# A change to a kernel

A Trainium2 kernel in raw Bass. Each change is traced through the code before it is run; then its result is given, and at the end why.

## The inputs

The reference program's inputs, by name, type and shape:

~~~text
dense_ctx: float32 [512, 16]
ids: int32 [512, 39]
tbl_0: float32 [1000, 16]
tbl_1: float32 [12500, 16]
tbl_2: float32 [1000, 16]
tbl_3: float32 [12500, 16]
tbl_4: float32 [12500, 16]
tbl_5: float32 [12500, 16]
tbl_6: float32 [125000, 16]
tbl_7: float32 [1250, 16]
tbl_8: float32 [125000, 16]
tbl_9: float32 [12500, 16]
tbl_10: float32 [1250, 16]
tbl_11: float32 [12500, 16]
tbl_12: float32 [125000, 16]
tbl_13: float32 [12500, 16]
tbl_14: float32 [1000, 16]
tbl_15: float32 [125000, 16]
tbl_16: float32 [125000, 16]
tbl_17: float32 [1000, 16]
tbl_18: float32 [1250, 16]
tbl_19: float32 [1250, 16]
tbl_20: float32 [125000, 16]
tbl_21: float32 [1000, 16]
tbl_22: float32 [125000, 16]
tbl_23: float32 [12500, 16]
tbl_24: float32 [125000, 16]
tbl_25: float32 [12500, 16]
tbl_26: float32 [1250, 16]
tbl_27: float32 [12500, 16]
tbl_28: float32 [12500, 16]
tbl_29: float32 [1000, 16]
tbl_30: float32 [1000, 16]
tbl_31: float32 [12500, 16]
tbl_32: float32 [125000, 16]
tbl_33: float32 [1000, 16]
tbl_34: float32 [1000, 16]
tbl_35: float32 [12500, 16]
tbl_36: float32 [1250, 16]
tbl_37: float32 [12500, 16]
tbl_38: float32 [125000, 16]
W_top1: float32 [272, 512]
b_top1: float32 [512]
W_top2: float32 [512, 256]
b_top2: float32 [256]
W_top3: float32 [256, 1]
L0_rec_W0: float32 [1521, 128]
L0_rec_W1: float32 [4992, 128]
~~~

## The kernel

This version passes the check below.

~~~python
from contextlib import ExitStack
import concourse.bass as bass
from concourse import mybir
F32 = mybir.dt.float32
F32R = mybir.dt.float32r
BF16 = mybir.dt.bfloat16
I32 = mybir.dt.int32
ALU = mybir.AluOpType
ACT = mybir.ActivationFunctionType
P = 128
B, NF, D, O = 512, 39, 16, 128
CTX, H1, H2 = 16, 512, 256
TILE = 128
TILES = B // TILE
PAIRS = NF * (NF + 1) // 2
KT = -(-PAIRS // P)
REM = PAIRS - (KT - 1) * P
LEAP = 32
R = 3 * NF
COLS = 512
GROUPS = TILE * D // COLS
GB = COLS // D
BB = P // D
SUB = GB // BB
MX = NF + 1
SELS = KT + 1
GS = TILES * GROUPS
M1, M2 = H1 // P, H2 // P
STEP = KT
BACK = STEP - 1
ROWS0 = 2 * NF
TURNED = R + BACK
WIN = BACK + NF + 2 * STEP
EARLY = 32
CHUNKS = 4
NR = 6
NH = 3
NL = 2
NE = 2
CH = GS * CHUNKS
def tiles_of(i):
    return (0,) if i == 0 else (2 * i - 1, 2 * i)
def right_index(c):
    return c // CHUNKS * (CHUNKS - 1) + max(c % CHUNKS - 1, 0)
def right_chunk(rc):
    return rc // (CHUNKS - 1) * CHUNKS + 1 + rc % (CHUNKS - 1)
def turns_first(q):
    return q % GROUPS == GROUPS - 1 and q < GS - 1
L2_SHARE = 6
def layer2_part(c):
    t, i = c // (GROUPS * CHUNKS) - 1, c % (GROUPS * CHUNKS) - (CHUNKS + 1)
    if t < 0 or t == TILES - 1 or i < 0:
        return None
    m0 = i * L2_SHARE
    return (t, m0, min(m0 + L2_SHARE, NF)) if m0 < NF else None
def mlp_tile(q):
    return q // GROUPS - 1 if q % GROUPS == GROUPS - 1 and q >= GROUPS else None
def turn_entries():
    tile = [[("tile", t, b) for b in range(4)] for t in range(TILES)]
    group = [[("e", q, 0)] + [("z", q, j) for j in range(SUB)] for q in range(GS)]
    out = tile[0]
    for q in range(GS):
        out = out + (tile[q // GROUPS + 1] if turns_first(q) else []) + (group[q - 1] if q else [])
    return out + group[GS - 1]
def field(m):
    return (m - BACK) % NF
def cin_tower(nc, A, out):
    ctx = ExitStack()
    with ctx:
        def sb(name, shape, dt=F32):
            return ctx.enter_context(nc.sbuf_tensor(name, shape, dt))
        def sem(name):
            return ctx.enter_context(nc.semaphore(name))
        def windows(ap, offset, *dims):
            return bass.AP(ap.tensor, ap.offset + offset, [ap.ap[0]] + [list(d) for d in dims])
        ident = sb("ident", [P, P])
        sel = sb("sel", [NF, SELS, P], BF16)
        pick = sb("pick", [NF, WIN], BF16)
        own = sb("own", [P, BB])
        onehot = sb("onehot", [P, SELS, WIN], BF16)
        wr = sb("wr", [R, KT, 2, O], F32R)
        w1 = sb("w1", [P, NF, O])
        wt1 = sb("wt1", [P, 2, H1])
        wt1_ctx = sb("wt1_ctx", [CTX, H1])
        wt2 = sb("wt2", [P, M1, H2])
        wt3 = sb("wt3", [P, M2])
        b1 = sb("b1", [P, M1])
        b2 = sb("b2", [P, M2])
        ctx_t = sb("ctx_t", [CTX, B])
        ids = sb("ids", [P, TILES, NF], I32)
        emb = sb("emb", [P, NE, NF * D])
        ext = sb("ext", [P, D, TURNED])
        turned = [sb(f"turned{p}", [TURNED, GROUPS, COLS]) for p in range(2)]
        left = [sb(f"left{p}", [R, COLS]) for p in range(NL)]
        prod0 = [sb(f"prod0{p}", [ROWS0, COLS]) for p in range(2)]
        right_all = sb("right", [P, NR * 2, COLS])
        right = [right_all[:, 2 * p:2 * p + 2, :] for p in range(NR)]
        prod_hi_all = sb("prod_hi", [P, NH * 2, COLS], F32R)
        prod_hi = [prod_hi_all[:, 2 * p:2 * p + 2, :] for p in range(NH)]
        prod_lo_all = sb("prod_lo", [P, NH * 2, COLS], F32R)
        prod_lo = [prod_lo_all[:, 2 * p:2 * p + 2, :] for p in range(NH)]
        x1t_sb = [sb(f"x1t_sb{p}", [P, COLS]) for p in range(2)]
        x1_sb = [sb(f"x1_sb{p}", [P, SUB, O]) for p in range(2)]
        diag = [sb(f"diag{p}", [P, SUB, BB, MX]) for p in range(2)]
        z_sb = [sb(f"z_sb{p}", [P, MX, TILE]) for p in range(2)]
        r2_sb = sb("r2_sb", [P, TILE])
        h1_sb = sb("h1_sb", [P, M1, TILE])
        h2_sb = sb("h2_sb", [P, M2, TILE])
        y_sb = sb("y_sb", [1, B])
        from_ctx = sb("from_ctx", [P, M1, B])
        h1_sum = sb("h1_sum", [P, M1, TILE])
        warm = sb("warm", [1, 1])
        spare = right_all[:, :, :].rearrange("p a b -> p (a b)")
        spare_hi = prod_hi_all[:, :, :].rearrange("p a b -> p (a b)")
        spare_lo = prod_lo_all[:, :, :].rearrange("p a b -> p (a b)")
        w0 = spare[:, 0:KT * O]
        w0_mirror = spare[:, KT * O:2 * KT * O]
        w0_parts = spare_hi[:, 0:2 * KT * O].rearrange("p (k h o) -> p k h o", h=2, o=O)
        place = [spare_lo[:, p * STEP * R:(p + 1) * STEP * R] for p in range(3)]
        bank = [ctx.enter_context(nc.psum_tensor(f"bank{n}", [P, 512], F32)) for n in range(8)]
        ps_x = bank[0:2]
        ps_turn = bank[2:5]
        ps_mlp = bank[5]
        ps_left = bank[6:8]
        ps_place = bank[0:7]
        ps_onehot = bank[7]
        ps_last1 = [bank[n][:, 0:TILE] for n in (6, 7, 0, 1)]
        ps_last2 = bank[2:2 + M2]
        ps_last_y = bank[4]
        turn_order = turn_entries()
        def turn_bank(*entry):
            return ps_turn[turn_order.index(entry) % 3]
        def x_bank(q):
            return ps_x[q % 2]
        s_ids = sem("s_ids")
        s_sel = sem("s_sel")
        s_ident = sem("s_ident")
        s_w0 = sem("s_w0")
        s_w1 = sem("s_w1")
        s_ctx_in = sem("s_ctx_in")
        s_wt = sem("s_wt")
        s_ps_onehot = sem("s_ps_onehot")
        s_onehot = sem("s_onehot")
        s_w0_sum = sem("s_w0_sum")
        s_w0_hi = sem("s_w0_hi")
        s_w0_lo = sem("s_w0_lo")
        s_twice = sem("s_twice")
        s_place = sem("s_place")
        s_placed = sem("s_placed")
        s_wr_a = sem("s_wr_a")
        s_wr_d = sem("s_wr_d")
        s_own = sem("s_own")
        s_ones = sem("s_ones")
        s_gather_early = [sem(f"s_gather_early{t}") for t in range(TILES)]
        s_gather = [sem(f"s_gather{t}") for t in range(TILES)]
        s_ext = sem("s_ext")
        s_turn = sem("s_turn")
        s_turned_a = sem("s_turned_a")
        s_turned_d = sem("s_turned_d")
        s_left_in = [sem(f"s_left_in{p}") for p in range(NL)]
        s_right_in = [sem(f"s_right_in{p}") for p in range(NR)]
        s_left_ps = sem("s_left_ps")
        s_prod = sem("s_prod")
        s_hi = sem("s_hi")
        s_lo = sem("s_lo")
        s_l1 = sem("s_l1")
        s_x1t = sem("s_x1t")
        s_xt = sem("s_xt")
        s_x1 = sem("s_x1")
        s_m = sem("s_m")
        s_diag = sem("s_diag")
        s_z = sem("s_z")
        s_z_sb = sem("s_z_sb")
        s_r2 = sem("s_r2")
        s_r2_sb = sem("s_r2_sb")
        s_ctx = sem("s_ctx")
        s_from_ctx = sem("s_from_ctx")
        s_h1_sum = sem("s_h1_sum")
        s_h1 = sem("s_h1")
        s_h1_sb = sem("s_h1_sb")
        s_h2 = sem("s_h2")
        s_h2_sb = sem("s_h2_sb")
        s_y = sem("s_y")
        s_y_sb = sem("s_y_sb")
        s_out = sem("s_out")
        block = ctx.enter_context(nc.Block())
        @block.sync
        def _(sp):
            sp.dma_start(ids[:, :, :], A["ids"].rearrange("(t p) f -> p t f", p=P)).then_inc(s_ids, 16)
            sp.dma_start(sel[:, :, :], A["sel"][0:NF, :, :].bitcast(BF16)).then_inc(s_sel, 16)
            for j0, j1, f0 in ((0, BACK, NF - BACK), (BACK, BACK + NF, 0), (BACK + NF, WIN, 0)):
                sp.dma_start(pick[:, j0:j1], A["sel_m"][0:NF, f0:f0 + j1 - j0].bitcast(BF16)).then_inc(s_sel, 16)
            sp.dma_start(w0, A["w0"].rearrange("p k o -> p (k o)")).then_inc(s_w0, 16)
            sp.dma_start(w0_mirror, A["w0_mirror"].rearrange("p k o -> p (k o)")).then_inc(s_w0, 16)
            sp.dma_start(ident[:, :], A["ident"]).then_inc(s_ident, 16)
            sp.dma_start(wt1_ctx[:, :], A["wt1_ctx"]).then_inc(s_ctx_in, 16)
            sp.dma_start(ctx_t[:, :], A["ctx_t"]).then_inc(s_ctx_in, 16)
            sp.dma_start(b1[:, :], A["b1"]).then_inc(s_ctx_in, 16)
            sp.dma_start(w1[:, :, :], A["w1"]).then_inc(s_w1, 16)
            sp.dma_start(wt1[:, :, :], A["wt1"]).then_inc(s_wt, 16)
            sp.dma_start(wt2[:, :, :], A["wt2"]).then_inc(s_wt, 16)
            sp.dma_start(wt3[:, :], A["wt3"]).then_inc(s_wt, 16)
            sp.dma_start(b2[:, :], A["b2"]).then_inc(s_wt, 16)
            def load_left(q):
                t, g = divmod(q, GROUPS)
                if q >= NL:
                    sp.wait_ge(s_left_ps, q - NL + 1)
                for i in range(3):
                    sp.dma_start(left[q % NL][i * NF:(i + 1) * NF, :],
                                 turned[t % 2][BACK + STEP * i:BACK + STEP * i + NF, g, :],
                                 ).then_inc(s_left_in[q % NL], 16)
            def load_right(c):
                q, i = divmod(c, CHUNKS)
                t, g = divmod(q, GROUPS)
                rc = right_index(c)
                if rc >= NR:
                    sp.wait_ge(s_lo, right_chunk(rc - NR) + 1)
                for n, k in enumerate(tiles_of(i)):
                    sp.dma_start(right[rc % NR][0:R, n, :], turned[t % 2][k:k + R, g, :]).then_inc(s_right_in[rc % NR], 16)
            for q in range(GS):
                if q % GROUPS == 0:
                    sp.wait_ge(s_turned_a, 2 * (q // GROUPS + 1))
                    sp.wait_ge(s_turned_d, 2 * (q // GROUPS + 1))
                load_left(q)
                for i in range(1, CHUNKS):
                    load_right(q * CHUNKS + i)
            sp.wait_ge(s_y_sb, TILES)
            sp.dma_start(out.rearrange("b o -> o b"), y_sb[:, :]).then_inc(s_out, 16)
            sp.wait_ge(s_out, 16)
        @block.gpsimd
        def _(pool):
            pool.wait_ge(s_ids, 16)
            for t in range(TILES):
                if t >= NE:
                    pool.wait_ge(s_ext, 3 * (t - NE + 1))
                for f in range(NF):
                    nc.gpsimd.indirect_dma_start(
                        out=emb[:, t % NE, f * D:(f + 1) * D], out_offset=None, in_=A[f"tbl_{f}"],
                        in_offset=bass.IndirectOffsetOnAxis(ap=ids[:, t, f:f + 1], axis=0),
                    ).then_inc(s_gather_early[t] if f < EARLY else s_gather[t], 16)
        def take_turned(copy, t, b):
            return copy(turned[t % 2][:, :, :].rearrange("r g (j d b) -> r d (g j) b", d=D, b=BB)[:, b * 4:(b + 1) * 4, :, :],
                        turn_bank("tile", t, b)[0:TURNED, :].rearrange("r (d n b) -> r d n b", d=4, b=BB))
        @block.scalar
        def _(act):
            def extend(t):
                if t:
                    act.wait_ge(s_turn, 4 * t)
                fields = emb[:, t % NE, :].rearrange("p (f d) -> p d f", d=D)
                thrice = ext[:, :, BACK:TURNED].rearrange("p d (i f) -> p i d f", i=3)
                for f0, f1, there in ((0, EARLY, s_gather_early[t]), (EARLY, NF, s_gather[t])):
                    act.wait_ge(there, 16 * (f1 - f0))
                    nc.scalar.copy(thrice[:, :, :, f0:f1], fields[:, :, f0:f1].unsqueeze(1).to_broadcast([P, 3, D, f1 - f0]),
                                   ).then_inc(s_ext, 1)
                nc.scalar.copy(ext[:, :, 0:BACK], fields[:, :, NF - BACK:NF]).then_inc(s_ext, 1)
            def take_turned_a(t):
                for b in (0, 2):
                    act.wait_ge(s_turn, 4 * t + b + 1)
                    take_turned(nc.scalar.copy, t, b).then_inc(s_turned_a, 1)
            def take_left(q):
                act.wait_ge(s_left_in[q % NL], 48 * (q // NL + 1))
                if q >= 2:
                    act.wait_ge(s_prod, (q - 1) * CHUNKS)
                nc.scalar.copy(ps_left[q % 2][0:R, :], left[q % NL][0:R, :]).then_inc(s_left_ps, 1)
            def split_hi(c):
                if c >= CH:
                    return
                act.wait_ge(s_prod, c + 1)
                if c >= NH:
                    act.wait_ge(s_l1, c - NH + 1)
                if c % CHUNKS == 0:
                    nc.scalar.copy(prod_hi[c % NH][0:ROWS0, 0, :], prod0[c // CHUNKS % 2][:, :]).then_inc(s_hi, 1)
                else:
                    nc.scalar.copy(prod_hi[c % NH][0:R], right[right_index(c) % NR][0:R]).then_inc(s_hi, 1)
            def take_x1t(q):
                act.wait_ge(s_l1, (q + 1) * CHUNKS)
                nc.scalar.copy(x1t_sb[q % 2][:, :], x_bank(q)[:, :]).then_inc(s_x1t, 1)
            def take_x1(q):
                act.wait_ge(s_xt, q + 1)
                nc.scalar.copy(x1_sb[q % 2][:, :, :],
                               x_bank(q)[:, :].rearrange("p (j o) -> p j o", j=SUB)).then_inc(s_x1, 1)
            def take_z(q, j):
                act.wait_ge(s_z, q * SUB + j + 1)
                t, g = divmod(q, GROUPS)
                b0 = g * GB + j * BB
                nc.scalar.copy(z_sb[t % 2][:, :, b0:b0 + BB].rearrange("n m b -> n b m"),
                               turn_bank("z", q, j)[:, 0:BB * MX].rearrange("n (b m) -> n b m", m=MX)).then_inc(s_z_sb, 1)
            def take_r2(t):
                act.wait_ge(s_r2, t + 1)
                nc.scalar.copy(r2_sb[:, :], ps_mlp[:, 0:TILE]).then_inc(s_r2_sb, 1)
            def take_h1(t):
                act.wait_ge(s_h1_sum, t + 1)
                nc.scalar.activation(h1_sb[:, :, :], h1_sum[:, :, :], ACT.Relu).then_inc(s_h1_sb, 1)
            def take_h2(t):
                act.wait_ge(s_h2, t + 1)
                for m in range(M2):
                    last = nc.scalar.activation(h2_sb[:, m, :], ps_mlp[:, m * TILE:(m + 1) * TILE], ACT.Relu,
                                                bias=b2[:, m:m + 1])
                last.then_inc(s_h2_sb, 1)
            def take_y(t):
                act.wait_ge(s_y, t + 1)
                nc.scalar.copy(y_sb[:, t * TILE:(t + 1) * TILE], ps_mlp[0:1, 0:TILE]).then_inc(s_y_sb, 1)
            act.wait_ge(s_ids, 16)
            nc.scalar.copy(warm[:, :], ids[0:1, 0, 0:1])
            act.wait_ge(s_w0_sum, 1)
            nc.scalar.copy(w0_parts[:, :, 0, :], w0.rearrange("p (k o) -> p k o", o=O)).then_inc(s_w0_hi, 1)
            act.wait_ge(s_ctx_in, 16 * 3)
            for m in range(M1):
                act.wait_ge(s_ctx, m + 1)
                nc.scalar.activation(from_ctx[:, m, :], bank[m][:, :], ACT.Identity,
                                     bias=b1[:, m:m + 1]).then_inc(s_from_ctx, 1)
            act.wait_ge(s_placed, 2 * KT)
            for k in range(0, KT, 2):
                r = ROWS0 if k == 0 else R
                nc.scalar.copy(wr[0:r, k, :, :], ps_place[k][0:r, 0:2 * O].rearrange("p (h o) -> p h o", h=2)).then_inc(s_wr_a, 1)
            extend(0)
            take_turned_a(0)
            take_left(0)
            for c in range(2):
                split_hi(c)
            act.wait_ge(s_wt, 16 * 4)
            for q in range(GS):
                for i in range(CHUNKS):
                    c = q * CHUNKS + i
                    split_hi(c + 2)
                    if q > 0:
                        if i == 0:
                            take_x1t(q - 1)
                        if i == 1:
                            take_x1(q - 1)
                    if i == 1 and q < GS - 1:
                        take_left(q + 1)
                    if q > 0:
                        if i == 3:
                            take_z(q - 1, 0)
                            take_z(q - 1, 1)
                    if q > 1 and i == 0:
                        take_z(q - 2, 2)
                        take_z(q - 2, 3)
                    if i == 0 and turns_first(q):
                        extend(q // GROUPS + 1)
                        take_turned_a(q // GROUPS + 1)
                    before = layer2_part(c - 1) if c else None
                    if before and before[2] == NF:
                        take_r2(before[0])
                    t = mlp_tile(q)
                    if t is not None and i == 2:
                        take_h1(t)
                    if t is not None and i == 3:
                        take_h2(t)
                    if q and mlp_tile(q - 1) is not None and i == 0:
                        take_y(mlp_tile(q - 1))
            take_x1t(GS - 1)
            for j in (2, 3):
                take_z(GS - 2, j)
            take_y(TILES - 2)
            take_x1(GS - 1)
            for j in range(SUB):
                take_z(GS - 1, j)
            take_r2(TILES - 1)
            for m in range(M1):
                act.wait_ge(s_h1, TILES - 1 + m + 1)
                nc.scalar.activation(h1_sb[:, m, :], ps_last1[m], ACT.Relu, bias=b1[:, m:m + 1]).then_inc(s_h1_sb, 1)
            for m in range(M2):
                act.wait_ge(s_h2, TILES - 1 + m + 1)
                nc.scalar.activation(h2_sb[:, m, :], ps_last2[m][:, 0:TILE], ACT.Relu,
                                     bias=b2[:, m:m + 1]).then_inc(s_h2_sb, 1)
            act.wait_ge(s_y, TILES)
            nc.scalar.copy(y_sb[:, B - TILE:B], ps_last_y[0:1, 0:TILE]).then_inc(s_y_sb, 1)
        @block.vector
        def _(dve):
            def take_turned_d(t):
                for b in (1, 3):
                    dve.wait_ge(s_turn, 4 * t + b + 1)
                    take_turned(nc.vector.tensor_copy, t, b).then_inc(s_turned_d, 1)
            def multiply(c):
                if c >= CH:
                    return
                q, i = divmod(c, CHUNKS)
                t, g = divmod(q, GROUPS)
                if i == 0:
                    dve.wait_ge(s_left_ps, q + 1)
                    nc.vector.tensor_tensor(prod0[q % 2][:, :], turned[t % 2][0:ROWS0, g, :], ps_left[q % 2][0:ROWS0, :],
                                            ALU.mult).then_inc(s_prod, 1)
                    return
                rc = right_index(c)
                dve.wait_ge(s_right_in[rc % NR], 32 * (rc // NR + 1))
                nc.vector.tensor_tensor(right[rc % NR][0:R], right[rc % NR][0:R],
                                        ps_left[q % 2][0:R, :].unsqueeze(1).to_broadcast([R, 2, COLS]),
                                        ALU.mult).then_inc(s_prod, 1)
            def split_lo(c):
                if c >= CH:
                    return
                dve.wait_ge(s_hi, c + 1)
                dve.wait_ge(s_prod, c + 1)
                if c % CHUNKS == 0:
                    nc.vector.tensor_tensor(prod_lo[c % NH][0:ROWS0, 0, :], prod0[c // CHUNKS % 2][:, :],
                                            prod_hi[c % NH][0:ROWS0, 0, :].bitcast(F32), ALU.subtract).then_inc(s_lo, 1)
                else:
                    nc.vector.tensor_tensor(prod_lo[c % NH][0:R], right[right_index(c) % NR][0:R],
                                            prod_hi[c % NH][0:R].bitcast(F32), ALU.subtract).then_inc(s_lo, 1)
            def spread(q, j):
                if j == 0:
                    dve.wait_ge(s_m, q + 1)
                if q >= 2:
                    dve.wait_ge(s_z, (q - 2) * SUB + j + 1)
                e_m = turn_bank("e", q, 0)[:, j * NF:(j + 1) * NF].unsqueeze(1)
                nc.vector.tensor_tensor(diag[q % 2][:, j, :, 0:NF], e_m.to_broadcast([P, BB, NF]),
                                        own[:, :].unsqueeze(2).to_broadcast([P, BB, NF]),
                                        ALU.mult).then_inc(s_diag, 1)
            def add_ctx(t):
                dve.wait_ge(s_h1, t + 1)
                nc.vector.tensor_tensor(h1_sum[:, :, :], ps_mlp[:, :].rearrange("p (m b) -> p m b", m=M1),
                                        from_ctx[:, :, t * TILE:(t + 1) * TILE], ALU.add).then_inc(s_h1_sum, 1)
            def meet(k2):
                r = P if k2 < KT - 1 else REM
                for n, (a, b) in enumerate(((0, k2 + 1), (k2 + 1, 0))):
                    e = 2 * k2 + n
                    if e >= 3:
                        dve.wait_ge(s_placed, e - 2)
                    to = place[e % 3][0:r, :]
                    last = nc.vector.tensor_tensor(to.rearrange("p (k i m) -> p k i m", k=STEP, i=3),
                                                   windows(onehot[0:r, a, :], BACK, (0, STEP), (STEP, 3), (1, NF)),
                                                   windows(ps_onehot[0:r, b * WIN:(b + 1) * WIN], 0,
                                                           (1, STEP), (0, 3), (1, NF)), ALU.mult)
                    if n:
                        last.then_inc(s_twice, 1)
                        dve.wait_ge(s_twice, k2 + 1)
                        last = nc.vector.tensor_tensor(to[:, BACK * R:BACK * R + NF], to[:, BACK * R:BACK * R + NF].bitcast(F32),
                                                       to[:, BACK * R:BACK * R + NF].bitcast(F32), ALU.subtract)
                    last.then_inc(s_place, 1)
            dve.wait_ge(s_ident, 16)
            nc.vector.tensor_reduce(own[:, :], ident[:, :].rearrange("p (d c) -> p c d", c=BB), mybir.AxisListType.X,
                                    ALU.add).then_inc(s_own, 1)
            dve.wait_ge(s_own, 1)
            for p in range(2):
                nc.vector.tensor_copy(diag[p][:, :, :, NF:MX],
                                      own[:, :].unsqueeze(1).unsqueeze(3).to_broadcast([P, SUB, BB, 1]),
                                      ).then_inc(s_ones, 1)
            dve.wait_ge(s_ps_onehot, 1)
            nc.vector.tensor_copy(onehot[:, :, :], ps_onehot[:, 0:SELS * WIN].rearrange("p (k f) -> p k f", f=WIN),
                                  ).then_inc(s_onehot, 1)
            dve.wait_ge(s_w0, 16 * 2)
            nc.vector.tensor_tensor(w0, w0, w0_mirror, ALU.add).then_inc(s_w0_sum, 1)
            dve.wait_ge(s_onehot, 1)
            meet(0)
            dve.wait_ge(s_w0_hi, 1)
            dve.wait_ge(s_w0_sum, 1)
            nc.vector.tensor_tensor(w0_parts[:, :, 1, :], w0.rearrange("p (k o) -> p k o", o=O),
                                    w0_parts[:, :, 0, :].bitcast(F32), ALU.subtract).then_inc(s_w0_lo, 1)
            for k2 in range(1, KT):
                meet(k2)
            dve.wait_ge(s_placed, 2 * KT)
            for k in range(1, KT, 2):
                nc.vector.tensor_copy(wr[:, k, :, :],
                                      ps_place[k][0:R, 0:2 * O].rearrange("p (h o) -> p h o", h=2)).then_inc(s_wr_d, 1)
            take_turned_d(0)
            dve.wait_ge(s_from_ctx, M1)
            multiply(0)
            for c in range(2):
                multiply(c + 1)
                split_lo(c)
            for q in range(GS):
                for i in range(CHUNKS):
                    c = q * CHUNKS + i
                    split_lo(c + 2)
                    if i == 0 and turns_first(q):
                        take_turned_d(q // GROUPS + 1)
                    if q > 0 and i < 2:
                        spread(q - 1, 2 * i)
                        spread(q - 1, 2 * i + 1)
                    if i == 2 and mlp_tile(q) is not None:
                        add_ctx(mlp_tile(q))
                    multiply(c + 3)
            for j in range(SUB):
                spread(GS - 1, j)
        @block.tensor
        def _(pe):
            def take_turn(*entry):
                e = turn_order.index(entry)
                if e >= 3:
                    kind, n, j = turn_order[e - 3]
                    if kind == "tile":
                        pe.wait_ge(s_turned_d if j % 2 else s_turned_a, 2 * n + j // 2 + 1)
                    elif kind == "e":
                        pe.wait_ge(s_diag, (n + 1) * SUB)
                    else:
                        pe.wait_ge(s_z_sb, n * SUB + j + 1)
                return turn_bank(*entry)
            def turn_tile(t):
                for b in range(4):
                    ps = take_turn("tile", t, b)
                    if b == 0:
                        pe.wait_ge(s_ext, 3 * (t + 1))
                    for d in range(4):
                        last = nc.tensor.transpose(ps[0:TURNED, d * TILE:(d + 1) * TILE], ext[:, b * 4 + d, :], ident[:, :])
                    last.then_inc(s_turn, 1)
            def layer1(c):
                q, i = divmod(c, CHUNKS)
                x = x_bank(q)[:, :]
                r = R if i else ROWS0
                if i == 0 and q >= 2:
                    pe.wait_ge(s_x1, q - 1)
                hi, lo = prod_hi[c % NH], prod_lo[c % NH]
                pe.wait_ge(s_hi, c + 1)
                for n, k in enumerate(tiles_of(i)):
                    nc.tensor.matmul(x, wr[0:r, k, 1, :], hi[0:r, n, :], start=(k == 0), stop=False)
                    nc.tensor.matmul(x, wr[0:r, k, 0, :], hi[0:r, n, :], start=False, stop=False)
                pe.wait_ge(s_lo, c + 1)
                for n, k in enumerate(tiles_of(i)):
                    last = nc.tensor.matmul(x, wr[0:r, k, 0, :], lo[0:r, n, :], start=False, stop=(k == KT - 1))
                last.then_inc(s_l1, 1)
            def turn_x1(q):
                pe.wait_ge(s_x1t, q + 1)
                for j in range(SUB):
                    last = nc.tensor.transpose(x_bank(q)[:, j * O:(j + 1) * O], x1t_sb[q % 2][:, j * P:(j + 1) * P],
                                               ident[:, :])
                last.then_inc(s_xt, 1)
            def turn_e(q):
                t, g = divmod(q, GROUPS)
                ps = take_turn("e", q, 0)
                for j in range(SUB):
                    last = nc.tensor.transpose(ps[:, j * NF:(j + 1) * NF], turned[t % 2][0:NF, g, j * P:(j + 1) * P],
                                               ident[0:NF, 0:NF])
                last.then_inc(s_m, 1)
            def interact(q, j):
                if j == 0:
                    pe.wait_ge(s_x1, q + 1)
                pe.wait_ge(s_diag, q * SUB + j + 1)
                nc.tensor.matmul(take_turn("z", q, j)[:, 0:BB * MX], x1_sb[q % 2][:, j, :],
                                 diag[q % 2][:, j, :, :].rearrange("p b m -> p (b m)"),
                                 start=True, stop=True).then_inc(s_z, 1)
            def layer2(t, m0, m1):
                if m0 == 0:
                    pe.wait_ge(s_z_sb, (t + 1) * (GROUPS * SUB))
                    if t:
                        pe.wait_ge(s_y_sb, t)
                for m in range(m0, m1):
                    last = nc.tensor.matmul(ps_mlp[:, 0:TILE], w1[:, field(m), :], z_sb[t % 2][:, m, :],
                                            start=(m == 0), stop=(m == NF - 1))
                if m1 == NF:
                    last.then_inc(s_r2, 1)
            def hidden1(t):
                pe.wait_ge(s_r2_sb, t + 1)
                for m in range(M1):
                    o, w = ps_mlp[:, m * TILE:(m + 1) * TILE], slice(m * P, (m + 1) * P)
                    nc.tensor.matmul(o, wt1[:, 0, w], z_sb[t % 2][:, NF, :], start=True, stop=False)
                    last = nc.tensor.matmul(o, wt1[:, 1, w], r2_sb[:, :], start=False, stop=True)
                last.then_inc(s_h1, 1)
            def hidden2(t):
                pe.wait_ge(s_h1_sb, t + 1)
                for m in range(M2):
                    for c in range(M1):
                        last = nc.tensor.matmul(ps_mlp[:, m * TILE:(m + 1) * TILE], wt2[:, c, m * P:(m + 1) * P],
                                                h1_sb[:, c, :], start=(c == 0), stop=(c == M1 - 1))
                last.then_inc(s_h2, 1)
            def output(t):
                pe.wait_ge(s_h2_sb, t + 1)
                for c in range(M2):
                    last = nc.tensor.matmul(ps_mlp[0:1, 0:TILE], wt3[:, c:c + 1], h2_sb[:, c, :],
                                            start=(c == 0), stop=(c == M2 - 1))
                last.then_inc(s_y, 1)
            pe.wait_ge(s_sel, 16 * 4)
            for k in range(SELS):
                last = nc.tensor.matmul(ps_onehot[:, k * WIN:(k + 1) * WIN], sel[:, k, :], pick[:, :],
                                        start=True, stop=True)
            last.then_inc(s_ps_onehot, 1)
            pe.wait_ge(s_ctx_in, 16 * 3)
            for m in range(M1):
                nc.tensor.matmul(bank[m][:, :], wt1_ctx[:, m * P:(m + 1) * P], ctx_t[:, :],
                                 start=True, stop=True).then_inc(s_ctx, 1)
            pe.wait_ge(s_from_ctx, M1)
            pe.wait_ge(s_w0_lo, 1)
            for e in range(2 * KT):
                k2 = e // 2
                r = P if k2 < KT - 1 else REM
                pe.wait_ge(s_place, e + 1)
                for k in range(KT):
                    rows = ROWS0 if k == 0 else R
                    last = nc.tensor.matmul(ps_place[k][0:rows, 0:2 * O], place[e % 3][0:r, k * R:k * R + rows],
                                            w0_parts[0:r, k2, :, :].rearrange("p h o -> p (h o)"),
                                            start=(e == 0), stop=(e == 2 * KT - 1))
                last.then_inc(s_placed, 1)
            pe.wait_ge(s_ident, 16)
            pe.wait_ge(s_ones, 2)
            pe.wait_ge(s_wr_a, (KT + 1) // 2)
            pe.wait_ge(s_wr_d, KT // 2)
            turn_tile(0)
            pe.wait_ge(s_w1, 16)
            pe.wait_ge(s_wt, 16 * 4)
            for q in range(GS):
                if turns_first(q):
                    turn_tile(q // GROUPS + 1)
                for i in range(CHUNKS):
                    c = q * CHUNKS + i
                    if q > 0 and i == 0:
                        turn_e(q - 1)
                    layer1(c)
                    if q > 0:
                        if i == 1:
                            turn_x1(q - 1)
                        if i >= 2:
                            interact(q - 1, 2 * i - 4)
                            interact(q - 1, 2 * i - 3)
                    part = layer2_part(c)
                    if part:
                        layer2(*part)
                    t = mlp_tile(q)
                    if t is not None:
                        if i == 1:
                            hidden1(t)
                        if i == 2:
                            hidden2(t)
                        if i == 3:
                            output(t)
            turn_e(GS - 1)
            turn_x1(GS - 1)
            t = TILES - 1
            w1_part = [slice(m * P, (m + 1) * P) for m in range(M1)]
            for m in range(M1 - 1):
                nc.tensor.matmul(ps_last1[m], wt1_ctx[:, w1_part[m]], ctx_t[:, t * TILE:B], start=True, stop=False)
            for j in range(SUB):
                interact(GS - 1, j)
            nc.tensor.matmul(ps_last1[M1 - 1], wt1_ctx[:, w1_part[M1 - 1]], ctx_t[:, t * TILE:B], start=True, stop=False)
            layer2(t, 0, NF)
            for m in range(M1):
                nc.tensor.matmul(ps_last1[m], wt1[:, 0, w1_part[m]], z_sb[t % 2][:, NF, :], start=False, stop=False)
            pe.wait_ge(s_r2_sb, TILES)
            for m in range(M1):
                nc.tensor.matmul(ps_last1[m], wt1[:, 1, w1_part[m]], r2_sb[:, :], start=False, stop=True).then_inc(s_h1, 1)
            for m in range(M2):
                for c in range(M1):
                    if m == 0:
                        pe.wait_ge(s_h1_sb, TILES - 1 + c + 1)
                    last = nc.tensor.matmul(ps_last2[m][:, 0:TILE], wt2[:, c, m * P:(m + 1) * P], h1_sb[:, c, :],
                                            start=(c == 0), stop=(c == M1 - 1))
                last.then_inc(s_h2, 1)
            for c in range(M2):
                pe.wait_ge(s_h2_sb, TILES - 1 + c + 1)
                last = nc.tensor.matmul(ps_last_y[0:1, 0:TILE], wt3[:, c:c + 1], h2_sb[:, c, :],
                                        start=(c == 0), stop=(c == M2 - 1))
            last.then_inc(s_y, 1)
_TABLES = [f"tbl_{f}" for f in range(NF)]
def _places():
    return ([[(row, k)] for k in range(KT - 1) for row in range(P)]
            + [[(row + LEAP * place, KT - 1) for place in range(3)] for row in range(REM)])
def _left(row):
    low = 3 * LEAP
    return row % LEAP if row < low else LEAP + (row - low) % (NF - LEAP)
_PAIRS = [(m, n) for n in range(NF) for m in range(n + 1)]
def _first_order():
    return {place: pair for pair, places in zip(_PAIRS, _places()) for place in places}
def _shared_order():
    room = [[] for _ in range(NF)]
    for places in _places():
        room[_left(places[0][0])].append(places)
    taken = [[] for _ in range(NF)]
    def put(pair, tried):
        for m in pair:
            if m not in tried:
                tried.add(m)
                if len(taken[m]) < len(room[m]):
                    taken[m].append(pair)
                    return True
                for other in list(taken[m]):
                    if put(other, tried):
                        taken[m].remove(other)
                        taken[m].append(pair)
                        return True
        return False
    for pair in _PAIRS:
        placed = put(pair, set())
        assert placed
    return {place: (left, n if m == left else m) for left in range(NF)
            for (m, n), places in zip(taken[left], room[left]) for place in places}
def _laid_out(inputs):
    import numpy as np
    a = {name: np.ascontiguousarray(inputs[name]) for name in ["ids"] + _TABLES}
    c = {}
    w = np.asarray(inputs["L0_rec_W0"])
    orders = {"w0": _shared_order(), "w0f": _first_order()}
    for name, order in orders.items():
        rows = np.zeros((P, KT, O), w.dtype)
        mirror = np.zeros((P, KT, O), w.dtype)
        for (row, k), (m, n) in order.items():
            rows[row, k] = w[m * NF + n]
            if m != n:
                mirror[row, k] = w[n * NF + m]
        a[name], a[name + "_mirror"] = rows, mirror
    a["w1"] = np.ascontiguousarray(np.asarray(inputs["L0_rec_W1"]).reshape(NF, O, O).transpose(1, 0, 2))
    wt1 = np.asarray(inputs["W_top1"])
    a["wt1"] = np.ascontiguousarray(wt1[:2 * O].reshape(2, P, H1).transpose(1, 0, 2))
    a["wt1_ctx"] = np.ascontiguousarray(wt1[2 * O:])
    a["wt2"] = np.ascontiguousarray(np.asarray(inputs["W_top2"]).reshape(M1, P, H2).transpose(1, 0, 2))
    a["wt3"] = np.ascontiguousarray(np.asarray(inputs["W_top3"]).reshape(M2, P).T)
    a["b1"] = np.ascontiguousarray(np.asarray(inputs["b_top1"]).reshape(M1, P).T)
    a["b2"] = np.ascontiguousarray(np.asarray(inputs["b_top2"]).reshape(M2, P).T)
    a["ctx_t"] = np.ascontiguousarray(np.asarray(inputs["dense_ctx"]).T)
    one = 0x3F80
    sel = np.zeros((R, SELS, P), np.uint16)
    sel_first = np.zeros((R, 2 * KT, P), np.uint16)
    for part in range(3):
        for row in range(P):
            sel[part * NF + _left(row), 0, row] = one
        for (row, k), pair in orders["w0"].items():
            sel[part * NF + pair[1], k + 1, row] = one
        for (row, k), pair in orders["w0f"].items():
            sel_first[part * NF + pair[1], k, row] = one
            sel_first[part * NF + pair[0], KT + k, row] = one
    c["sel"], c["sel_first"] = sel, sel_first
    sel_m = np.zeros((R, NF), np.uint16)
    for row in range(R):
        sel_m[row, row % NF] = one
    c["sel_m"] = sel_m
    own = np.zeros((P, BB), np.float32)
    own[np.arange(P), np.arange(P) // D] = 1
    c["own"] = own
    c["ident"] = np.eye(P, dtype=np.float32)
    c["ident16"] = np.eye(P, dtype=np.uint16) * one
    a.update(c)
    return a
def kernel(**inputs):
    import concourse.bacc as _bacc
    from concourse.bass_utils import run_bass_kernel_spmd as _run
    nc = _bacc.Bacc("TRN2", target_bir_lowering=False, num_devices=1)
    arrays, args = {}, {}
    for name, a in _laid_out(inputs).items():
        arrays[f"in_{name}"] = a
        args[name] = nc.dram_tensor(f"in_{name}", a.shape, mybir.dt.from_np(a.dtype), kind="ExternalInput").ap()
    y = nc.dram_tensor("out_y", (B, 1), F32, kind="ExternalOutput").ap()
    cin_tower(nc, args, y)
    return _run(nc, [arrays], core_ids=[0]).results[0]["out_y"]
~~~

## The check

Each version is built for the chip and then run in the instruction-level simulator with its race detector on. The run must end, and the outputs must be finite and agree with the reference within bounds. A version can fail by a data race, a semaphore race, a deadlock, NaN or inf, wrong values, a read of memory that it has not written, or a refusal by the build. The simulator fills memory that was never written with NaN and refuses most reads of bytes that still belong to an earlier tile.

## Change 1, to the kernel above

~~~diff
--- before.py
+++ after.py
@@ -33,8 +33,7 @@
 WIN = BACK + NF + 2 * STEP
 EARLY = 32
 CHUNKS = 4
-NR = 6
-NH = 3
+NR = 9
 NL = 2
 NE = 2
 CH = GS * CHUNKS
@@ -57,11 +56,12 @@
     return q // GROUPS - 1 if q % GROUPS == GROUPS - 1 and q >= GROUPS else None
 def turn_entries():
     tile = [[("tile", t, b) for b in range(4)] for t in range(TILES)]
-    group = [[("e", q, 0)] + [("z", q, j) for j in range(SUB)] for q in range(GS)]
+    e = [[("e", q, 0)] for q in range(GS)]
+    z = [[("z", q, j) for j in range(SUB)] for q in range(GS)]
     out = tile[0]
     for q in range(GS):
-        out = out + (tile[q // GROUPS + 1] if turns_first(q) else []) + (group[q - 1] if q else [])
-    return out + group[GS - 1]
+        out = out + (tile[q // GROUPS + 1] if turns_first(q) else []) + (z[q - 1] if q else []) + e[q]
+    return out + z[GS - 1]
 def field(m):
     return (m - BACK) % NF
 def cin_tower(nc, A, out):
@@ -78,7 +78,7 @@
         pick = sb("pick", [NF, WIN], BF16)
         own = sb("own", [P, BB])
         onehot = sb("onehot", [P, SELS, WIN], BF16)
-        wr = sb("wr", [R, KT, 2, O], F32R)
+        wr = sb("wr", [R, KT, O])
         w1 = sb("w1", [P, NF, O])
         wt1 = sb("wt1", [P, 2, H1])
         wt1_ctx = sb("wt1_ctx", [CTX, H1])
@@ -95,11 +95,6 @@
         prod0 = [sb(f"prod0{p}", [ROWS0, COLS]) for p in range(2)]
         right_all = sb("right", [P, NR * 2, COLS])
         right = [right_all[:, 2 * p:2 * p + 2, :] for p in range(NR)]
-        prod_hi_all = sb("prod_hi", [P, NH * 2, COLS], F32R)
-        prod_hi = [prod_hi_all[:, 2 * p:2 * p + 2, :] for p in range(NH)]
-        prod_lo_all = sb("prod_lo", [P, NH * 2, COLS], F32R)
-        prod_lo = [prod_lo_all[:, 2 * p:2 * p + 2, :] for p in range(NH)]
-        x1t_sb = [sb(f"x1t_sb{p}", [P, COLS]) for p in range(2)]
         x1_sb = [sb(f"x1_sb{p}", [P, SUB, O]) for p in range(2)]
         diag = [sb(f"diag{p}", [P, SUB, BB, MX]) for p in range(2)]
         z_sb = [sb(f"z_sb{p}", [P, MX, TILE]) for p in range(2)]
@@ -111,12 +106,11 @@
         h1_sum = sb("h1_sum", [P, M1, TILE])
         warm = sb("warm", [1, 1])
         spare = right_all[:, :, :].rearrange("p a b -> p (a b)")
-        spare_hi = prod_hi_all[:, :, :].rearrange("p a b -> p (a b)")
-        spare_lo = prod_lo_all[:, :, :].rearrange("p a b -> p (a b)")
         w0 = spare[:, 0:KT * O]
         w0_mirror = spare[:, KT * O:2 * KT * O]
-        w0_parts = spare_hi[:, 0:2 * KT * O].rearrange("p (k h o) -> p k h o", h=2, o=O)
-        place = [spare_lo[:, p * STEP * R:(p + 1) * STEP * R] for p in range(3)]
+        w0_parts = sb("w0_parts", [P, KT, 2, O], F32R)
+        place_all = sb("place", [P, 3, STEP * R], F32R)
+        place = [place_all[:, p, :] for p in range(3)]
         bank = [ctx.enter_context(nc.psum_tensor(f"bank{n}", [P, 512], F32)) for n in range(8)]
         ps_x = bank[0:2]
         ps_turn = bank[2:5]
@@ -161,11 +155,7 @@
         s_right_in = [sem(f"s_right_in{p}") for p in range(NR)]
         s_left_ps = sem("s_left_ps")
         s_prod = sem("s_prod")
-        s_hi = sem("s_hi")
-        s_lo = sem("s_lo")
         s_l1 = sem("s_l1")
-        s_x1t = sem("s_x1t")
-        s_xt = sem("s_xt")
         s_x1 = sem("s_x1")
         s_m = sem("s_m")
         s_diag = sem("s_diag")
@@ -214,7 +204,7 @@
                 t, g = divmod(q, GROUPS)
                 rc = right_index(c)
                 if rc >= NR:
-                    sp.wait_ge(s_lo, right_chunk(rc - NR) + 1)
+                    sp.wait_ge(s_l1, right_chunk(rc - NR) + 1)
                 for n, k in enumerate(tiles_of(i)):
                     sp.dma_start(right[rc % NR][0:R, n, :], turned[t % 2][k:k + R, g, :]).then_inc(s_right_in[rc % NR], 16)
             for q in range(GS):
@@ -262,21 +252,8 @@
                 if q >= 2:
                     act.wait_ge(s_prod, (q - 1) * CHUNKS)
                 nc.scalar.copy(ps_left[q % 2][0:R, :], left[q % NL][0:R, :]).then_inc(s_left_ps, 1)
-            def split_hi(c):
-                if c >= CH:
-                    return
-                act.wait_ge(s_prod, c + 1)
-                if c >= NH:
-                    act.wait_ge(s_l1, c - NH + 1)
-                if c % CHUNKS == 0:
-                    nc.scalar.copy(prod_hi[c % NH][0:ROWS0, 0, :], prod0[c // CHUNKS % 2][:, :]).then_inc(s_hi, 1)
-                else:
-                    nc.scalar.copy(prod_hi[c % NH][0:R], right[right_index(c) % NR][0:R]).then_inc(s_hi, 1)
-            def take_x1t(q):
+            def take_x1(q):
                 act.wait_ge(s_l1, (q + 1) * CHUNKS)
-                nc.scalar.copy(x1t_sb[q % 2][:, :], x_bank(q)[:, :]).then_inc(s_x1t, 1)
-            def take_x1(q):
-                act.wait_ge(s_xt, q + 1)
                 nc.scalar.copy(x1_sb[q % 2][:, :, :],
                                x_bank(q)[:, :].rearrange("p (j o) -> p j o", j=SUB)).then_inc(s_x1, 1)
             def take_z(q, j):
@@ -310,36 +287,27 @@
                 nc.scalar.activation(from_ctx[:, m, :], bank[m][:, :], ACT.Identity,
                                      bias=b1[:, m:m + 1]).then_inc(s_from_ctx, 1)
             act.wait_ge(s_placed, 2 * KT)
-            for k in range(0, KT, 2):
-                r = ROWS0 if k == 0 else R
-                nc.scalar.copy(wr[0:r, k, :, :], ps_place[k][0:r, 0:2 * O].rearrange("p (h o) -> p h o", h=2)).then_inc(s_wr_a, 1)
+            for k in range(KT):
+                r = R if k else ROWS0
+                nc.scalar.copy(wr[0:r, k, :], ps_place[k][0:r, 0:O]).then_inc(s_wr_a, 1)
             extend(0)
             take_turned_a(0)
             take_left(0)
-            for c in range(2):
-                split_hi(c)
             act.wait_ge(s_wt, 16 * 4)
             for q in range(GS):
                 for i in range(CHUNKS):
                     c = q * CHUNKS + i
-                    split_hi(c + 2)
                     if q > 0:
                         if i == 0:
-                            take_x1t(q - 1)
-                        if i == 1:
                             take_x1(q - 1)
-                    if i == 1 and q < GS - 1:
-                        take_left(q + 1)
-                    if q > 0:
-                        if i == 3:
-                            take_z(q - 1, 0)
-                            take_z(q - 1, 1)
-                    if q > 1 and i == 0:
-                        take_z(q - 2, 2)
-                        take_z(q - 2, 3)
                     if i == 0 and turns_first(q):
                         extend(q // GROUPS + 1)
                         take_turned_a(q // GROUPS + 1)
+                    if i == 1 and q < GS - 1:
+                        take_left(q + 1)
+                    if q > 0 and 1 <= i < 3:
+                        take_z(q - 1, 2 * i - 2)
+                        take_z(q - 1, 2 * i - 1)
                     before = layer2_part(c - 1) if c else None
                     if before and before[2] == NF:
                         take_r2(before[0])
@@ -350,11 +318,8 @@
                         take_h2(t)
                     if q and mlp_tile(q - 1) is not None and i == 0:
                         take_y(mlp_tile(q - 1))
-            take_x1t(GS - 1)
-            for j in (2, 3):
-                take_z(GS - 2, j)
+            take_x1(GS - 1)
             take_y(TILES - 2)
-            take_x1(GS - 1)
             for j in range(SUB):
                 take_z(GS - 1, j)
             take_r2(TILES - 1)
@@ -380,6 +345,8 @@
                 t, g = divmod(q, GROUPS)
                 if i == 0:
                     dve.wait_ge(s_left_ps, q + 1)
+                    if q >= 2:
+                        dve.wait_ge(s_l1, (q - 2) * CHUNKS + 1)
                     nc.vector.tensor_tensor(prod0[q % 2][:, :], turned[t % 2][0:ROWS0, g, :], ps_left[q % 2][0:ROWS0, :],
                                             ALU.mult).then_inc(s_prod, 1)
                     return
@@ -388,17 +355,6 @@
                 nc.vector.tensor_tensor(right[rc % NR][0:R], right[rc % NR][0:R],
                                         ps_left[q % 2][0:R, :].unsqueeze(1).to_broadcast([R, 2, COLS]),
                                         ALU.mult).then_inc(s_prod, 1)
-            def split_lo(c):
-                if c >= CH:
-                    return
-                dve.wait_ge(s_hi, c + 1)
-                dve.wait_ge(s_prod, c + 1)
-                if c % CHUNKS == 0:
-                    nc.vector.tensor_tensor(prod_lo[c % NH][0:ROWS0, 0, :], prod0[c // CHUNKS % 2][:, :],
-                                            prod_hi[c % NH][0:ROWS0, 0, :].bitcast(F32), ALU.subtract).then_inc(s_lo, 1)
-                else:
-                    nc.vector.tensor_tensor(prod_lo[c % NH][0:R], right[right_index(c) % NR][0:R],
-                                            prod_hi[c % NH][0:R].bitcast(F32), ALU.subtract).then_inc(s_lo, 1)
             def spread(q, j):
                 if j == 0:
                     dve.wait_ge(s_m, q + 1)
@@ -451,24 +407,22 @@
             for k2 in range(1, KT):
                 meet(k2)
             dve.wait_ge(s_placed, 2 * KT)
-            for k in range(1, KT, 2):
-                nc.vector.tensor_copy(wr[:, k, :, :],
-                                      ps_place[k][0:R, 0:2 * O].rearrange("p (h o) -> p h o", h=2)).then_inc(s_wr_d, 1)
+            for k in range(KT):
+                r = R if k else ROWS0
+                dve.wait_ge(s_wr_a, k + 1)
+                nc.vector.tensor_tensor(wr[0:r, k, :], wr[0:r, k, :], ps_place[k][0:r, O:2 * O], ALU.add).then_inc(s_wr_d, 1)
             take_turned_d(0)
             dve.wait_ge(s_from_ctx, M1)
-            multiply(0)
-            for c in range(2):
-                multiply(c + 1)
-                split_lo(c)
+            for c in range(3):
+                multiply(c)
             for q in range(GS):
                 for i in range(CHUNKS):
                     c = q * CHUNKS + i
-                    split_lo(c + 2)
+                    if q > 0 and i == 0:
+                        for j in range(SUB):
+                            spread(q - 1, j)
                     if i == 0 and turns_first(q):
                         take_turned_d(q // GROUPS + 1)
-                    if q > 0 and i < 2:
-                        spread(q - 1, 2 * i)
-                        spread(q - 1, 2 * i + 1)
                     if i == 2 and mlp_tile(q) is not None:
                         add_ctx(mlp_tile(q))
                     multiply(c + 3)
@@ -497,25 +451,17 @@
                     last.then_inc(s_turn, 1)
             def layer1(c):
                 q, i = divmod(c, CHUNKS)
-                x = x_bank(q)[:, :]
+                x = x_bank(q)
                 r = R if i else ROWS0
                 if i == 0 and q >= 2:
                     pe.wait_ge(s_x1, q - 1)
-                hi, lo = prod_hi[c % NH], prod_lo[c % NH]
-                pe.wait_ge(s_hi, c + 1)
+                pe.wait_ge(s_prod, c + 1)
                 for n, k in enumerate(tiles_of(i)):
-                    nc.tensor.matmul(x, wr[0:r, k, 1, :], hi[0:r, n, :], start=(k == 0), stop=False)
-                    nc.tensor.matmul(x, wr[0:r, k, 0, :], hi[0:r, n, :], start=False, stop=False)
-                pe.wait_ge(s_lo, c + 1)
-                for n, k in enumerate(tiles_of(i)):
-                    last = nc.tensor.matmul(x, wr[0:r, k, 0, :], lo[0:r, n, :], start=False, stop=(k == KT - 1))
+                    prod = right[right_index(c) % NR][0:r, n, :] if i else prod0[q % 2][:, :]
+                    for j in range(SUB):
+                        last = nc.tensor.matmul(x[:, j * O:(j + 1) * O], prod[:, j * P:(j + 1) * P], wr[0:r, k, :],
+                                                start=(k == 0 and j == 0), stop=(k == KT - 1 and j == SUB - 1))
                 last.then_inc(s_l1, 1)
-            def turn_x1(q):
-                pe.wait_ge(s_x1t, q + 1)
-                for j in range(SUB):
-                    last = nc.tensor.transpose(x_bank(q)[:, j * O:(j + 1) * O], x1t_sb[q % 2][:, j * P:(j + 1) * P],
-                                               ident[:, :])
-                last.then_inc(s_xt, 1)
             def turn_e(q):
                 t, g = divmod(q, GROUPS)
                 ps = take_turn("e", q, 0)
@@ -583,8 +529,7 @@
                 last.then_inc(s_placed, 1)
             pe.wait_ge(s_ident, 16)
             pe.wait_ge(s_ones, 2)
-            pe.wait_ge(s_wr_a, (KT + 1) // 2)
-            pe.wait_ge(s_wr_d, KT // 2)
+            pe.wait_ge(s_wr_d, KT)
             turn_tile(0)
             pe.wait_ge(s_w1, 16)
             pe.wait_ge(s_wt, 16 * 4)
@@ -593,15 +538,12 @@
                     turn_tile(q // GROUPS + 1)
                 for i in range(CHUNKS):
                     c = q * CHUNKS + i
-                    if q > 0 and i == 0:
-                        turn_e(q - 1)
                     layer1(c)
-                    if q > 0:
-                        if i == 1:
-                            turn_x1(q - 1)
-                        if i >= 2:
-                            interact(q - 1, 2 * i - 4)
-                            interact(q - 1, 2 * i - 3)
+                    if q > 0 and 1 <= i < 3:
+                        interact(q - 1, 2 * i - 2)
+                        interact(q - 1, 2 * i - 1)
+                    if i == 3:
+                        turn_e(q)
                     part = layer2_part(c)
                     if part:
                         layer2(*part)
@@ -613,8 +555,6 @@
                             hidden2(t)
                         if i == 3:
                             output(t)
-            turn_e(GS - 1)
-            turn_x1(GS - 1)
             t = TILES - 1
             w1_part = [slice(m * P, (m + 1) * P) for m in range(M1)]
             for m in range(M1 - 1):
~~~

### Trace

1. The hunks in order.
   - `NR` goes from 6 to 9 and `NH` is dropped.
   - `turn_entries` places `e[q]` after `z[q-1]`.
   - `wr` becomes F32 `[R, KT, O]`.
   - `prod_hi`, `prod_lo` and `x1t_sb` go. `w0_parts` and `place` get their own buffers.
   - `s_hi`, `s_lo`, `s_x1t` and `s_xt` go. `load_right` waits on `s_l1`.
   - ScalarE loses `split_hi` and `take_x1t`. `take_x1` reads `x_bank` directly. All `wr` slices are copied on ScalarE and then added to on VectorE.
   - `take_z` and `spread` move, and `multiply` gains an `s_l1` wait.
   - `layer1` is fp32 with the product as stationary operand. `turn_x1` goes, `turn_e(q)` runs at i=3, and TensorE waits only for `s_wr_d`.

2. Space. Removed bytes per partition: 24576 for hi and lo, 4096 for `x1t_sb`, 3584 from `wr`. Added: 12288 for `right`, 7168 for `w0_parts`, 9828 for `place`. The net is a decrease.

3. `wr` setup. Does VectorE read `wr` or a PSUM bank that ScalarE is using? `dve.wait_ge(s_wr_a, k + 1)` orders the add after the copy out of `ps_place[k]`, and ScalarE is then on bank k+1. Each add has one PSUM input, which is legal. For k=0 only 78 rows are written and `layer1` reads `0:78`. The sum hi+lo restores the fp32 weight. TensorE waits `s_wr_d` 7, which covers ScalarE's part through VectorE.

4. `w0` and `w0_mirror` lie in `right` floats 0..1791, slots 0 and 1. The first `load_right` waits for `s_turned_a` and `s_turned_d`, which follow `turn_tile(0)`, which follows `s_wr_d` 7, after every read of `w0`. `w0_parts` and `place` alias nothing now.

5. Shape of `layer1`. The stationary operand is `prod[:, j*P:(j+1)*P]`, [78 or 117, 128]; moving is `wr[0:r, k, :]`, [r, 128]; output is `x[:, j*O:(j+1)*O]`, [128, 128]. It contracts over pairs and gives rows (d, b), columns o: the layout that the old transpose produced. All operands are F32.

6. Written-bits. Only k=0, j=0 has `start`. Do j=1..3 at k=0 add onto the bank's result from q-2? The Trainium skill's PSUM page says that `first_mm` clears the bits of the whole 2 KiB bank over the quadrants written, and that a later matmul without it overwrites where the bit is clear. The output covers 128 partitions, so all quadrants clear; j=1..3 overwrite, and k=1..6 accumulate. No other matmul enters the bank between. The late `stop` has no effect on hardware by the same page.

7. x banks. `layer1(4q)` waits `s_x1` q-1, which is `take_x1(q-2)`, the last reader of that bank. `take_x1(q)` waits `s_l1` 4(q+1), so the group is complete, while TensorE moves to the other bank. Its write of `x1_sb[q%2]` needs `interact(q-2)` done; TensorE issued those at group q-1, before `layer1(4q+3)`, and matmuls complete in order.

8. Right ring. rc=9 (c=13) reuses slot 0 and waits `s_l1` 2, after `layer1(1)`. rc=24 (c=33) waits 22. The last, rc=47 (c=63), waits `right_chunk(38)+1` = 52. `multiply(c)` runs about three chunks ahead of TensorE and the reload needs `s_l1` at c-11, so there is slack. Each slot gets two DMAs, 32 per round, and the next round starts only after the previous was waited on and consumed.

9. `prod0`. With the split gone, who guards the rewrite? q=2 waits `s_l1` 1 and q=15 waits 53, each the chunk that read that buffer. `layer1` waits `s_prod` c+1 for its write. The `ps_left` guard, `s_prod` (q-1)*4, still covers all readers of q-2.

10. Turn order against the issue order. List: tile0 at 0..3, e0 at 4, z0 at 5..8, e1 at 9, z1 at 10..13, e2 at 14, tile1 at 15..18, z2 at 19..22, e3 at 23. TensorE issues `turn_tile` at the top of q=3, `interact(q-1)` at i=1,2 and `turn_e(q)` at i=3: the same sequence. Four groups use 24 entries, a multiple of 3, so the bank pattern repeats.

11. Deadlock at q=3. Index 17 needs e2 freed, `s_diag` 12. VectorE runs `spread(2, j)` before `take_turned_d(1)`, and that needs only `s_m` 3 (`turn_e(2)`, already issued) and `s_z` up to 4. Index 15 needs z(1,2), `s_z_sb` 7, taken at ScalarE q=2, i=2. Index 18 needs `s_turned_a` 3, which ScalarE reaches after `take_x1(2)` and `extend(1)`. `multiply(15)` follows and feeds `layer1(15)`. No cycle.

12. Other groups. At q=1, z(0,2) at index 7 needs `s_diag` 4, given at VectorE q=1, i=0; z(0,3) needs `s_z_sb` 1, from `take_z(0,0)` at i=1. `take_left(2)` needs `s_prod` 4, already made. At q=7, `take_r2(0)` follows the layer 2 part at c=27; `hidden1` at i=1, `add_ctx` and `take_h1` at i=2, then `hidden2` follow in order. `multiply(32)` needs `take_left(8)`, whose tile is turned at i=0.

13. `turn_e(q)` reads `turned` with no direct wait. `layer1(4q+3)` before it waited `s_prod`, VectorE waited the right DMAs, and SP had waited both turned semaphores. Rewriting `turned` follows a later `s_turn`, after the older `turn_e` calls and all consumed DMAs.

14. Tail. Removing `turn_x1(15)` removes a wait on ScalarE. Banks 6 and 7 were last read by VectorE, covered by `s_prod` 64. Bank 0 was last read by `take_x1(14)`, covered by `s_x1` 15 at `interact(14, 0)`. Bank 1 is written only after `interact(15, 0)` waited `s_x1` 16. z(15,2) needs `s_diag` 64, given by VectorE's tail. `take_y(2)` follows `output(2)`, whose inputs ScalarE supplies in the loop.

15. Take-over of bank 6 by `take_left(0)`: VectorE's read of `ps_place[6]` precedes `s_wr_d` 7, hence `s_turn`, hence `take_turned_a(0)`, which ScalarE completed waiting for first.

16. Nothing stays open. The riskiest new access is the set of j=1..3 writes with no `start` into a shared bank, closed by `start=(k == 0 and j == 0)` issued first there. The removed tail waits are covered by `pe.wait_ge(s_x1, q + 1)`. The forecast is a pass, with leftover risk in a wait chain misread or a builder check on the flags.

Verdict before the run: it passes the check (chance of passing: 90 in 100).

### Result

The version passed the check. It also gave the right result on a Trainium2 chip.

## Why change 1 passed

A near version deadlocked:

~~~text
DeadlockException: Deadlock detected!
simulate(): machine quiescent with 23 timeline(s) still parked — deadlock:
  Core 0: PE waits for DVE, DVE waits for PE.
  Core 0: PE is stuck at I-1734 (Matmult, kernel.py:450): s_diag (Sem147) is 8 and must be
~~~

From that version to this one:

~~~diff
--- before.py
+++ after.py
@@ -419,9 +419,9 @@
                 for i in range(CHUNKS):
                     c = q * CHUNKS + i
-                    if i == 0 and turns_first(q):
-                        take_turned_d(q // GROUPS + 1)
                     if q > 0 and i == 0:
                         for j in range(SUB):
                             spread(q - 1, j)
+                    if i == 0 and turns_first(q):
+                        take_turned_d(q // GROUPS + 1)
                     if i == 2 and mlp_tile(q) is not None:
                         add_ctx(mlp_tile(q))
~~~

The easiest place to break is VectorE at q=3, i=0. `turn_entries` now puts e2 at index 14, just before tile 1 at 15 to 18. TensorE therefore cannot fill `("tile", 1, 2)`, index 17, until `pe.wait_ge(s_diag, (n + 1) * SUB)` sees 12. Only `spread(2, j)` takes `s_diag` from 8 to 12. Here the four calls of `spread(q - 1, j)` stand before `take_turned_d(q // GROUPS + 1)`. They need only `s_m` 3 and `s_z` up to 4, both already supplied.

The near version had the two blocks swapped. `take_turned_d(1)` takes b=1 at `s_turn` 6, then waits for 8 at b=3. TensorE stands at b=2, with `s_turn` at 6, waiting for `s_diag` 12. The spreads that would raise it sit behind VectorE's wait. The message shows this: PE and DVE wait for each other, with `s_diag` at 8.

The kernel before the change also took the turned tile first. Its list put tile 1 before e2, at 14 to 17, so its first three entries waited only for entries of group 1's z, through `s_z_sb`, and the fourth for the tile's own first entry, through `s_turned_a`. The rule comes from the code: a bank's next filler waits for its previous reader, so that reader must not sit behind a wait on the filler.

The trace in hindsight. The forecast was right. Step 11 decided it: it derived `s_diag` 12 for index 17 and noted that VectorE "runs `spread(2, j)` before `take_turned_d(1)`", which is exactly the order that the near version reversed. Its figures recount correctly, as do the ring waits 2, 22 and 52 of step 8 and the space terms of step 2 (32256 bytes removed, 29284 added). Step 16 ranks the writes without `start` as riskiest, while the near run shows a break in the turn order; step 6 still closes those writes soundly. The result settles the doubts left in step 16, a misread wait chain and a builder check on the flags.

To carry over. When a change reorders a list that assigns shared PSUM banks, find for each entry the one three places earlier, and check that the engine reading that earlier entry does so before it waits for the new entry or a later one.
